# Stage D (expert combine, shared experts, output projection): eight tiles per loop round, four-deep buffers and a longer software pipeline

A Trainium2 kernel in raw Bass, reviewed for correctness before it was run.

## The reference

~~~python
import numpy as np
import jax
import jax.numpy as jnp
def _softmax(x, axis=-1):
    return jax.nn.softmax(x, axis=axis)
def _gelu(x):
    return jax.nn.gelu(x, approximate=True)
def _silu(x):
    return jax.nn.silu(x)
def _sigmoid(x):
    return jax.nn.sigmoid(x)
def _layernorm(x, axis=-1, eps=1e-05):
    m = jnp.mean(x, axis=axis, keepdims=True)
    v = jnp.var(x, axis=axis, keepdims=True)
    return (x - m) / jnp.sqrt(v + eps)
def _scatter_add(tgt, idx, src, axis=0):
    return tgt.at[idx].add(src)
def _segment_sum(src, seg, n):
    return jax.ops.segment_sum(src, seg, n)
kernel_name = 'mk_prb_d1_jaxref_r4_92c536'
def setup_inputs(seed: int=0):
    np.random.seed(seed)
    _w = jnp.asarray
    def _L0_attn_setup():
        import jax, jax.numpy as jnp
        import numpy as np
        EMBED_DIM = 256
        NUM_HEADS = 16
        HEAD_DIM = EMBED_DIM // NUM_HEADS
        ROPE_BASE = 10000.0
        def rotate_half(x):
            d = x.shape[-1] // 2
            x1, x2 = (x[..., :d], x[..., d:])
            return jnp.concatenate((-x2, x1), axis=-1)
        key = jax.random.key(seed)
        k_x, k_wqkv, k_bqkv, k_wo, k_bo = jax.random.split(key, 5)
        C = EMBED_DIM
        x = jax.random.normal(k_x, (4, 512, C), dtype=jnp.float32)
        s = 1.0 / np.sqrt(C)
        W_qkv = jax.random.uniform(k_wqkv, (C, 3 * C), minval=-s, maxval=s, dtype=jnp.float32)
        b_qkv = jax.random.uniform(k_bqkv, (3 * C,), minval=-s, maxval=s, dtype=jnp.float32)
        W_out = jax.random.uniform(k_wo, (C, C), minval=-s, maxval=s, dtype=jnp.float32)
        b_out = jax.random.uniform(k_bo, (C,), minval=-s, maxval=s, dtype=jnp.float32)
        return {'x': x, 'W_qkv': W_qkv, 'b_qkv': b_qkv, 'W_out': W_out, 'b_out': b_out}
    _L0_attn_in = _L0_attn_setup()
    def _L0_ffn_setup():
        import jax, jax.numpy as jnp
        import numpy as np
        B, S, H = (2, 256, 256)
        E, F = (16, 128)
        G, TOPK_G, TOPK = (4, 2, 4)
        N_SHARED = 2
        ROUTE_SCALE = 1.0
        FS = N_SHARED * F
        def _gate(x, w_gate):
            T = x.shape[0]
            scores = jax.nn.sigmoid(x @ w_gate.T)
            sv = scores.reshape(T, G, E // G)
            group_scores = jax.lax.top_k(sv, 2)[0].sum(-1)
            top_groups = jax.lax.top_k(group_scores, TOPK_G)[1]
            allowed = jnp.zeros((T, G), dtype=bool).at[jnp.arange(T)[:, None], top_groups].set(True)
            masked = jnp.where(allowed[:, :, None], sv, -jnp.inf).reshape(T, E)
            _, idx = jax.lax.top_k(masked, TOPK)
            w = jnp.take_along_axis(scores, idx, axis=1)
            w = w / (w.sum(-1, keepdims=True) + 1e-06) * ROUTE_SCALE
            return (w, idx)
        def _swiglu(x, w1, w3, w2):
            return jax.nn.silu(x @ w1.T) * (x @ w3.T) @ w2.T
        key = jax.random.key(seed)
        ks = jax.random.split(key, 8)
        scale = 0.02
        return {'hidden_states': jax.random.normal(ks[0], (B, S, H), dtype=jnp.float32), 'w_gate': jax.random.normal(ks[1], (E, H), dtype=jnp.float32) * scale, 'w1_e': jax.random.normal(ks[2], (E, F, H), dtype=jnp.float32) * scale, 'w3_e': jax.random.normal(ks[3], (E, F, H), dtype=jnp.float32) * scale, 'w2_e': jax.random.normal(ks[4], (E, H, F), dtype=jnp.float32) * scale, 'w1_s': jax.random.normal(ks[5], (FS, H), dtype=jnp.float32) * scale, 'w3_s': jax.random.normal(ks[6], (FS, H), dtype=jnp.float32) * scale, 'w2_s': jax.random.normal(ks[7], (H, FS), dtype=jnp.float32) * scale}
    _L0_ffn_in = _L0_ffn_setup()
    _d = {'L0_attn_x': _L0_attn_in['x'], 'L0_attn_W_qkv': _L0_attn_in['W_qkv'], 'L0_attn_b_qkv': _L0_attn_in['b_qkv'], 'L0_attn_W_out': _L0_attn_in['W_out'], 'L0_attn_b_out': _L0_attn_in['b_out'], 'L0_ffn_w_gate': _L0_ffn_in['w_gate'], 'L0_ffn_w1_e': _L0_ffn_in['w1_e'], 'L0_ffn_w3_e': _L0_ffn_in['w3_e'], 'L0_ffn_w2_e': _L0_ffn_in['w2_e'], 'L0_ffn_w1_s': _L0_ffn_in['w1_s'], 'L0_ffn_w3_s': _L0_ffn_in['w3_s'], 'L0_ffn_w2_s': _L0_ffn_in['w2_s']}
    _x0 = _d['L0_attn_x']
    _d['L0_attn_x'] = jax.random.normal(jax.random.fold_in(jax.random.key(seed), 1), (4, 1024, 256), dtype=_x0.dtype)
    del _x0
    return _d
def reference(L0_attn_x, L0_attn_W_qkv, L0_attn_b_qkv, L0_attn_W_out, L0_attn_b_out, L0_ffn_w_gate, L0_ffn_w1_e, L0_ffn_w3_e, L0_ffn_w2_e, L0_ffn_w1_s, L0_ffn_w3_s, L0_ffn_w2_s):
    def _L0_attn_ref(x, W_qkv, b_qkv, W_out, b_out):
        import jax, jax.numpy as jnp
        import numpy as np
        EMBED_DIM = 256
        NUM_HEADS = 16
        HEAD_DIM = EMBED_DIM // NUM_HEADS
        ROPE_BASE = 10000.0
        def rotate_half(x):
            d = x.shape[-1] // 2
            x1, x2 = (x[..., :d], x[..., d:])
            return jnp.concatenate((-x2, x1), axis=-1)
        B, T, C = x.shape
        H, Dh = (NUM_HEADS, HEAD_DIM)
        qkv = (x @ W_qkv + b_qkv).reshape(B, T, 3, H, Dh).transpose(2, 0, 3, 1, 4)
        q, k, v = (qkv[0], qkv[1], qkv[2])
        inv_freq = 1.0 / ROPE_BASE ** (jnp.arange(0, Dh, 2, dtype=jnp.float32) / Dh)
        freqs = jnp.arange(T, dtype=jnp.float32)[:, None] * inv_freq[None, :]
        emb = jnp.concatenate((freqs, freqs), axis=-1)
        cos, sin = (jnp.cos(emb), jnp.sin(emb))
        q = q * cos + rotate_half(q) * sin
        k = k * cos + rotate_half(k) * sin
        scale = 1.0 / np.sqrt(Dh)
        attn = jax.nn.softmax(jnp.einsum('bhqd,bhkd->bhqk', q, k) * scale, axis=-1)
        out = jnp.einsum('bhqk,bhkd->bhqd', attn, v)
        out = out.transpose(0, 2, 1, 3).reshape(B, T, C)
        return out @ W_out + b_out
    def _L0_ffn_ref(hidden_states, w_gate, w1_e, w3_e, w2_e, w1_s, w3_s, w2_s):
        import jax, jax.numpy as jnp
        import numpy as np
        B, S, H = (2, 256, 256)
        E, F = (16, 128)
        G, TOPK_G, TOPK = (4, 2, 4)
        N_SHARED = 2
        ROUTE_SCALE = 1.0
        FS = N_SHARED * F
        def _gate(x, w_gate):
            T = x.shape[0]
            scores = jax.nn.sigmoid(x @ w_gate.T)
            sv = scores.reshape(T, G, E // G)
            group_scores = jax.lax.top_k(sv, 2)[0].sum(-1)
            top_groups = jax.lax.top_k(group_scores, TOPK_G)[1]
            allowed = jnp.zeros((T, G), dtype=bool).at[jnp.arange(T)[:, None], top_groups].set(True)
            masked = jnp.where(allowed[:, :, None], sv, -jnp.inf).reshape(T, E)
            _, idx = jax.lax.top_k(masked, TOPK)
            w = jnp.take_along_axis(scores, idx, axis=1)
            w = w / (w.sum(-1, keepdims=True) + 1e-06) * ROUTE_SCALE
            return (w, idx)
        def _swiglu(x, w1, w3, w2):
            return jax.nn.silu(x @ w1.T) * (x @ w3.T) @ w2.T
        shape = hidden_states.shape
        x = hidden_states.reshape(-1, H)
        weights, idx = _gate(x, w_gate)
        combine = (jax.nn.one_hot(idx, E, dtype=x.dtype) * weights[..., None]).sum(1)
        g = jax.nn.silu(jnp.einsum('th,efh->tef', x, w1_e))
        u = jnp.einsum('th,efh->tef', x, w3_e)
        routed = jnp.einsum('tef,ehf,te->th', g * u, w2_e, combine)
        shared = _swiglu(x, w1_s, w3_s, w2_s)
        return (routed + shared).reshape(shape)
    x = L0_attn_x
    xn = _layernorm(x, axis=-1)
    x = x + _L0_attn_ref(xn, L0_attn_W_qkv, L0_attn_b_qkv, L0_attn_W_out, L0_attn_b_out) + _L0_ffn_ref(xn, L0_ffn_w_gate, L0_ffn_w1_e, L0_ffn_w3_e, L0_ffn_w2_e, L0_ffn_w1_s, L0_ffn_w3_s, L0_ffn_w2_s)
    return x
_drawn_inputs = setup_inputs
def setup_inputs(seed=0):
    import zlib
    import numpy as np
    out = dict(_drawn_inputs(seed))
    spreads = {}
    factors = {'L0_attn_W_qkv': 5.048,
     'L0_ffn_w_gate': 8.0,
     'L0_ffn_w1_e': 8.0,
     'L0_ffn_w3_e': 8.0,
     'L0_ffn_w2_e': 8.0,
     'L0_ffn_w1_s': 3.383,
     'L0_ffn_w3_s': 3.348,
     'L0_ffn_w2_s': 3.351,
     'L0_attn_b_qkv': 3.683,
     'L0_attn_b_out': 7.065}
    for name, (base, spread) in spreads.items():
        noise = np.random.default_rng([zlib.crc32(name.encode()), seed]).standard_normal(out[name].shape)
        drawn = base * np.exp(spread * noise) if base else spread * noise
        out[name] = jnp.asarray(drawn.astype(out[name].dtype))
    for name, factor in factors.items():
        out[name] = (out[name] * factor).astype(out[name].dtype)
    return out
~~~

## The kernel before

This version passed the check below.

Parts that the change does not touch are left out, as marked.

~~~python
from contextlib import ExitStack
import numpy as np
import concourse.bass as bass
from concourse import mybir
F32 = mybir.dt.float32
BF16 = mybir.dt.bfloat16
I32, U32 = mybir.dt.int32, mybir.dt.uint32
ALU = mybir.AluOpType
ACT = mybir.ActivationFunctionType
AX = mybir.AxisListType
P = 128
B, T, C = 4, 1024, 256
N = B * T
H, D = 16, 16
NT = N // P
TPB = T // P
CC = C // P
E, F = 16, 128
NS = 2
G, TOPG, TOPK = 4, 2, 4
NX = N * TOPK // P + E
EPS = 1e-5
ROPE_BASE = 10000.0
HG = 4
NG = B * H // HG
GR = HG * D
QH = T // 2
VW = D + 1
Q_PART = [0, 0, 0, 1, 1, 2]
K_PART = [0, 1, 2, 0, 1, 0]
TERMS = len(Q_PART)
KR = TERMS * D
MR = 3
SCALE = D ** -0.5
def need(eng, sem, n):
    if isinstance(n, int) and n <= 0:
        return
    eng.wait_ge(sem, n)
def wait_alone(eng, sem, n, passed):
    eng.wait_ge(sem, n)
    eng.sem_inc(passed, 1)
class Chain:
    def __init__(self, eng, sem, passed=None):
        self.eng, self.sem, self.passed, self.base, self.n = eng, sem, passed, 0, 0
    def link(self, ins):
        self.n += 1
        ins.then_inc(self.sem, 1)
        self.follow(self.passed)
    def link_alone(self, ins, passed):
        self.n += 1
        ins.then_inc(self.sem, 1)
        self.follow(passed)
    def follow(self, passed):
        if passed is None:
            self.eng.wait_ge(self.sem, self.base + self.n)
        else:
            wait_alone(self.eng, self.sem, self.base + self.n, passed)
def rounds(eng, n, emit):
    emit(0)
    with eng.Fori(1, n) as j:
        emit(j)
def steps(eng, n, per, total, work):
    deepest = max(lag for lag, _ in work)
    def round_(j, count=per):
# ... lines 65 to 74 left out
def stage_a(nc, x, w_qkvg, b_qkv, rope, s_q, s_k, s_v, s_xn, keep):
    W = 3 * C + E
    with ExitStack() as ctx:
        sb = lambda n, s, d=F32: ctx.enter_context(nc.sbuf_tensor(n, s, d))
        ps = lambda n, s: ctx.enter_context(nc.psum_tensor(n, s, F32))
        sem = lambda n: ctx.enter_context(nc.semaphore(n))
# ... lines 81 to 134 left out
        TURN, PROJ, BACK, SPLIT = 1, 2, 4, 5
        @block.sync
        def _(sp):
# ... lines 138 to 146 left out
            def store_xn(k, t, b):
                sp.wait_ge(xn_ok, k + 1)
                sp.dma_start(s_xn[bass.ds(k * P, P), :], xn[:, t % 2, :]).then_inc(xn_out[t % 2], 16)
            def store_v(k, t, b):
                sp.wait_ge(vs_ok, k + 1)
                sp.dma_start(s_v[bass.ds(k * P, P), :, :], vst[:, t % 2, :, :]).then_inc(v_out[t % 2], 16)
            def store_parts(k, t, b):
                if t % 4 != 3:
# ... lines 155 to 274 left out
        def _(act):
# ... lines 276 to 278 left out
            def turn(k, t, b):
                act.wait_ge(xT_ok, k + 1)
                need(act, vg_ok, k - 1)
                nc.scalar.activation(xt[:, t % 2, :, :], pT[t % 2][:, 0:C].rearrange("p (c n) -> p c n", c=CC),
                                     ACT.Copy).then_inc(xt_ok, 1)
            def take(k, t, b):
                act.wait_ge(qk_ok, k + 1)
                need(act, qr_ok, k - 1)
                nc.scalar.activation(qks[:, t % 2, :], pQ[t % 2][:, :], ACT.Copy).then_inc(qks_ok, 1)
                act.wait_ge(vg_ok, k + 1)
                need(act, v_out[t % 2], (b * TPB // 2 + t // 2) * 16)
# ... lines 290 to 307 left out
            def part2(k, t, b):
                act.wait_ge(r1_ok, k + 1)
                c0 = (t % 4) * P
                nc.scalar.activation(stg[:, t // 4, 1, :, c0:c0 + P], r1[:, t % 2, :, :], ACT.Copy).then_inc(p2_ok, 1)
            steps(act, B, TPB, NT, [(BACK, part1), (TURN, turn), (SPLIT, part2), (PROJ, take)])
            act.wait_ge(pre_ok, 2)
            nc.scalar.activation(keep["pre"][:].rearrange("p n e -> p (n e)"), pQ[0][:, :], ACT.Copy)
            nc.scalar.activation(keep["tot"][:], pQ[1][:, 0:E], ACT.Copy).then_inc(keep_ok, 1)
        @block.tensor
        def _(pe):
# ... lines 318 to 321 left out
            def turn(k, t, b):
                pe.wait_ge(xn_ok, k + 1)
                need(pe, xt_ok, k - 1)
                for c in range(CC):
                    mm = pe.transpose(pT[t % 2][:, c * P:(c + 1) * P], xn[:, t % 2, c * P:(c + 1) * P], ident[:])
                mm.then_inc(xT_ok, 1)
            def project(k, t, b):
                pe.wait_ge(xt_ok, k + 1)
                need(pe, qks_ok, k - 1)
                pe.matmul(pQ[t % 2][:, :], ones3[:], bias3[:, 0:2 * C], start=True, stop=False)
                for c in range(CC):
                    mm = pe.matmul(pQ[t % 2][:, :], xt[:, t % 2, c, :], wsb[:, c, 0:2 * C],
                                   start=False, stop=(c == CC - 1))
                mm.then_inc(qk_ok, 1)
                need(pe, lg_ok, k - 1)
                pe.matmul(pV[t % 2][:, 0:C + E], ones3[:], bias3[:, 2 * C:W], start=True, stop=False)
                for c in range(CC):
                    mm = pe.matmul(pV[t % 2][:, 0:C + E], xt[:, t % 2, c, :], wsb[:, c, 2 * C:W],
                                   start=False, stop=(c == CC - 1))
                mm.then_inc(vg_ok, 1)
            def back(k, t, b):
                pe.wait_ge(qr_ok, k + 1)
                need(pe, r1_ok, k - 1)
                for blk in range(4):
                    mm = pe.transpose(pR[t % 2][:, blk * P:(blk + 1) * P], qr[:, t % 2, blk * P:(blk + 1) * P],
                                      ident[:])
                mm.then_inc(qrT_ok, 1)
            steps(pe, B, TPB, NT, [(BACK, back), (TURN, turn), (PROJ, project)])
            pe.wait_ge(mats_ok, 2)
# ... lines 351 to 354 left out
            for n in range(NT - 1):
                rest_n = NT - 1 - n
                mm = pe.matmul(pre[:, n + 1:NT, :], ones[:], sel[:, n:n + 1, :].to_broadcast([P, rest_n, E]),
                               start=False, stop=True, skip_group_check=True)
            mm.then_inc(pre_ok, 1)
            pe.wait_ge(cnt_ok, 1)
            pe.matmul(pQ[1][:, 0:E], ones[:], cnt[:], start=True, stop=True).then_inc(pre_ok, 1)
ROUTE_LINKS = 51
def route(nc, dve, own, gb, keep, b, piece, ex_ok, ex_used, sel_ok, passed):
    v = nc.vector
    tt = lambda o, x, y, op: own.link(v.tensor_tensor(o, x, y, op))
# ... lines 366 to 406 left out
    if piece == 5:
# ... lines 408 to 410 left out
        tt(gb["a"][:], gb["a"][:], gb["bq"][:], ALU.add)
        v.tensor_copy(keep["sel"][:, rows, :], gb["a"][:]).then_inc(sel_ok, 1)
    if piece == 6:
        running_count(v, own, gb, "a")
# ... lines 415 to 432 left out
QUADS = 16
KC = T // P
LOAD = 16 * 9
AHEAD = 22
SWITCH = (32 - AHEAD) // 2
# ... lines 438 to 457 left out
def plan_offsets(nc, own, plan, nt_ok, sums_ok):
    g = nc.gpsimd
    wait_alone(own.eng, nt_ok, 1, own.passed)
    for sh, src, dst in ((1, "nt", "c0"), (2, "c0", "c1"), (4, "c1", "c0"), (8, "c0", "c1")):
        own.link(g.tensor_copy(plan[dst][:, 0:sh], plan[src][:, 0:sh]))
# ... lines 463 to 482 left out
Q_RUNS = [(0, 1, 3), (1, 1, 2), (2, 1, 1)]
K_RUNS = [(0, 3, 1), (0, 2, 1), (0, 1, 1)]
def stage_b(nc, s_q, s_k, s_v, s_o, s_idx, w13, w2, w_out, b_out, keep):
    with ExitStack() as ctx:
        sb = lambda n, s, d=F32: ctx.enter_context(nc.sbuf_tensor(n, s, d))
        sem = lambda n: ctx.enter_context(nc.semaphore(n))
# ... lines 489 to 501 left out
        pm = [ctx.enter_context(nc.psum_tensor(f"pm{i}", [P, 2, 512], F32)) for i in range(2)]
        pst = [ctx.enter_context(nc.psum_tensor(f"pst{i}", [P, 512], F32)) for i in range(2)]
        po = [ctx.enter_context(nc.psum_tensor(f"po{i}", [P, 512], F32)) for i in range(2)]
# ... lines 505 to 527 left out
        FIRST = AHEAD + 1
        FIRST_ROWS = 18
        before = [sum(len(uses(i)) for i in range(k)) for k in range(QUADS + 1)]
        PER = before[QUADS]
# ... lines 532 to 534 left out
        def _(sp):
# ... lines 536 to 547 left out
            def load_v(buf, j, gg):
                sp.dma_start(vt[buf][:, :, :],
                             s_v[bass.ds((j // 2) * T, T), bass.ds((j % 2) * 2 * HG + gg * HG, HG), :]
                             .rearrange("(n p) h w -> p n (h w)", p=P)).then_inc(v_in[buf], 16)
            def rows(use, half, buf):
                sp.wait_ge(mx_free, use + 1)
                sp.dma_start(qt[buf][KR:KR + MR, half, :, :], mrow[:, half, :]).then_inc(mrow_in[half], 16)
# ... lines 555 to 594 left out
        def _(pool):
# ... lines 596 to 605 left out
            def split(n, half, last_use):
                own.base, own.n = start + n * 4, 0
                wait_alone(pool, mx_free, last_use + 1, passed)
                own.link(nc.gpsimd.tensor_scalar(mp[:, half, 0, :], mx[:, half, :], -1.0, 0.0, ALU.mult, ALU.add))
                own.link(nc.gpsimd.tensor_tensor(mrest[:], mx[:, half, :], mp[:, half, 0, :], ALU.add))
# ... lines 611 to 613 left out
            def send(n, sl, uses):
                if not (isinstance(uses, int) and uses == 0):
                    wait_alone(pool, plan_out[sl], 64 * uses, passed)
                nc.gpsimd.tensor_copy(plan["slot"][:, sl, :], keep["where"][:, bass.ds(n * TOPK, TOPK)])\
                    .then_inc(slot_ok, 1)
                nc.gpsimd.tensor_copy(plan["data"][:, sl:sl + 1], plan["tok"][:, bass.ds(n, 1)]).then_inc(slot_ok, 1)
                wait_alone(pool, slot_ok, 2 * (n + 1), passed)
                for k in range(TOPK):
                    pool.indirect_dma_start(
                        out=s_idx, out_offset=bass.IndirectOffsetOnAxis(ap=plan["slot"][:, sl, k:k + 1], axis=0),
                        in_=plan["data"][:, sl:sl + 1], in_offset=None).then_inc(plan_out[sl], 16)
            split(0, 0, 15)
            plan_offsets(nc, planned, plan, nt_ok, sums_ok)
            def body(j):
                for gg in range(2):
                    g = j * 2 + gg
                    for half in (1, 0):
# ... lines 631 to 636 left out
                        elif i == 1:
                            wait_alone(pool, zero_out, 16, passed)
                        else:
                            for n in (2 * i - 4, 2 * i - 3):
                                send(n, n % 2, n // 2)
            rounds(pool, NG // 2, body)
            for i in range(2):
                wait_alone(pool, plan_out[i], 64 * NT // 2, passed)
        @block.scalar
        def _(act):
# ... lines 647 to 660 left out
            def take_o(u, half):
                act.wait_ge(pv_ok, 8 * (u + 1))
                nc.scalar.activation(osb[:, :], po[half][:, :], ACT.Copy).then_inc(osb_ok, 1)
            act.wait_ge(po_ok, 1)
            rounds(act, NG // 2, body)
            take_o(2 * NG - 1, 1)
        @block.vector
        def _(dve):
# ... lines 669 to 671 left out
            nc.vector.memset(po[1][:, :], 0.0).then_inc(po_ok, 1)
            def maximum(use, slot, half, col):
                dve.wait_ge(mx_full, use + 1)
                nc.vector.tensor_reduce(mx[:, half, col:col + 1], pm[slot][:, :, :].rearrange("p a n -> p (a n)"),
                                        AX.X, ALU.max).then_inc(mx_free, 1)
            def maxrows(use, slot, half, sent):
                dve.wait_ge(mx_full, use + 1)
                need(dve, mrow_in[half], 16 * sent)
                nc.vector.tensor_copy(mrow[:, half, :], pm[slot][0:48, 0, 0:P]).then_inc(mx_free, 1)
            def normalise(use, slot, half, u, outs):
                dve.wait_ge(mx_full, use + 1)
                o = pm[slot][:, 0, :].rearrange("p (m w) -> p m w", w=32)
# ... lines 684 to 720 left out
            rounds(dve, NG // 2, body)
            normalise(FIRST + NG * PER, (FIRST + NG * PER) % 2, 1, 2 * NG - 1, NG - 1)
        @block.tensor
        def _(pe):
            def scores_max(buf, task, slot, use):
                for kk in range(2):
                    max_half(buf, task, slot, use, kk)
            def max_half(buf, task, slot, use, kk):
                half, h, qi = task // 16, task % 16 // 4, task % 4
                if kk == 0:
                    need(pe, mx_free, use - 1)
                mm = pe.matmul(pm[slot][:, kk, :], qt[buf][0:KR, half, h, qi * P:(qi + 1) * P],
                               kt[buf][0:KR, h, kk * 512:(kk + 1) * 512], start=True, stop=True)
                if kk == 1:
                    mm.then_inc(mx_full, 1)
            def turn_rows(slot, use, half, n):
                need(pe, mx_free, use - 1)
                pe.wait_ge(mp_ok, n + 1)
                pe.matmul(pm[slot][0:48, 0, 0:P], mp[:, half, :, :].rearrange("p a c -> p (a c)"), identb[:],
                          start=True, stop=True).then_inc(mx_full, 1)
            def turn_out(slot, use, u):
                need(pe, mx_free, use - 1)
                pe.wait_ge(osb_ok, u + 1)
                for n in range(4):
                    mm = pe.transpose(pm[slot][:, 0, n * P:(n + 1) * P], osb[:, n * P:(n + 1) * P], ident[:])
                mm.then_inc(mx_full, 1)
            def scores(buf, half, kc, h, s):
                need(pe, exp_ok, s - 1)
# ... lines 749 to 751 left out
            def pv(buf, k, q, u):
# ... lines 753 to 755 left out
                for h in range(HG):
                    mm = pe.matmul(po[k // 8][32 * h:32 * h + VW, :], vt[buf][:, k % 8, h * VW:(h + 1) * VW],
                                   pr[:, (k % 2) * 4 + h, :], start=(k % 8 == 0), stop=(k % 8 == 7),
                                   tile_position=(0, 32 * h))
                mm.then_inc(pv_ok, 1)
            pe.wait_ge(id_ok, 2)
            pe.wait_ge(row1_ok, 2)
# ... lines 763 to 769 left out
            def body(j):
                for gg in range(2):
                    g = j * 2 + gg
                    for k in range(QUADS):
# ... lines 774 to 792 left out
                        scores(gg, half, kc, 3, 4 * q + 3)
                        if not (isinstance(q, int) and q == 0):
                            pb, pk = (gg, k - 1) if k else (1 - gg, QUADS - 1)
                            pv(pb, pk, q - 1, 2 * g + pk // 8 if k else 2 * g - 1)
                        if len(us) == 3:
                            if us[2] == "out":
                                u = 2 * g + k // 8 - 1
                                if isinstance(u, int) and u < 0:
                                    need(pe, mx_free, place(g, k, 2) - 1)
                                    pe.matmul(pm[slots[2]][:, 0, 0:P], identb[:], identb[:], start=True,
# ... lines 803 to 809 left out
            pv(1, QUADS - 1, NG * QUADS - 1, 2 * NG - 1)
            end = FIRST + NG * PER
            turn_out(end % 2, end, 2 * NG - 1)
def stage_c(nc, s_xn, s_idx, s_y, keep):
    PER, HALF = 8, 4
    with ExitStack() as ctx:
        sb = lambda n, s, d=F32: ctx.enter_context(nc.sbuf_tensor(n, s, d))
        sem = lambda n: ctx.enter_context(nc.semaphore(n))
        w13, w2, eid = keep["w13"], keep["w2"], keep["eid"]
        idf = sb("idf", [NX // 2, 2, P])
        idx = sb("idx", [P, NX], U32)
        slot = sb("slot_c", [P, 2, HALF], U32)
        xg = sb("xg", [P, PER, C])
        xt = sb("xt_c", [P, 2, CC, P])
        sg = sb("sg_c", [P, 2, F])
# ... lines 825 to 828 left out
        pT, pG, pH, pY = ([ctx.enter_context(nc.psum_tensor(f"c_{n}{i}", [P, 512], F32)) for i in range(2)]
                          for n in ("pT", "pG", "pH", "pY"))
        id_ok, idf_in, idT_ok, idx_ok, slot_ok = (sem("c_" + n) for n in ("id_ok", "idf_in", "idT_ok", "idx_ok", "slot_ok"))
        g_in = [sem(f"g_in{i}") for i in range(PER)]
        y_out = [sem(f"yc_out{i}") for i in range(4)]
        xT_ok, xt_ok, gu_ok, sg_ok, hb_ok, hT_ok, ht_ok, yy_ok, ys_ok = (
            sem("c_" + n) for n in ("xT_ok", "xt_ok", "gu_ok", "sg_ok", "hb_ok", "hT_ok", "ht_ok", "yy_ok", "ys_ok"))
        pool_own, passed = sem("pool_own_c"), sem("passed_c")
        block = ctx.enter_context(nc.Block())
        UP, HT, DOWN = 1, 3, 4
        @block.sync
        def _(sp):
            sp.dma_start(idf[:], s_idx.rearrange("(q a p) o -> a q (p o)", q=2, p=P)).then_inc(idf_in, 16)
            def store(k, t, j):
                sp.wait_ge(ys_ok, k + 1)
                sp.dma_start(s_y[bass.ds(k * P, P), :], ys[:, t % 4, :]).then_inc(y_out[t % 4], 16)
            steps(sp, NX // PER, PER, NX, [(DOWN, store)])
            for i in range(4):
                sp.wait_ge(y_out[i], 16 * NX // 4)
        @block.gpsimd
        def _(pool):
# ... lines 850 to 854 left out
            def gather(k, t, j):
                half = t // HALF
                if t % HALF == 0:
                    if not isinstance(j, int):
                        for i in range(HALF):
                            wait_alone(pool, g_in[t + i], 16 * j, passed)
                    nc.gpsimd.tensor_copy(slot[:, half, :], idx[:, bass.ds(k, HALF)]).then_inc(slot_ok, 1)
                    wait_alone(pool, slot_ok, 2 * j + half + 1, passed)
                if not isinstance(j, int):
                    wait_alone(pool, xT_ok, k - PER + 1, passed)
                pool.indirect_dma_start(
                    out=xg[:, t, :], out_offset=None, in_=s_xn,
                    in_offset=bass.IndirectOffsetOnAxis(ap=slot[:, half, t % HALF:t % HALF + 1], axis=0))\
                    .then_inc(g_in[t], 16)
            steps(pool, NX // PER, PER, NX, [(0, gather)])
        @block.scalar
        def _(act):
            def turned(k, t, j):
                act.wait_ge(xT_ok, k + 1)
                need(act, gu_ok, k - 1)
                nc.scalar.activation(xt[:, t % 2, :, :], pT[t % 2][:, 0:C].rearrange("p (c n) -> p c n", c=CC),
                                     ACT.Copy).then_inc(xt_ok, 1)
            def silu(k, t, j):
                act.wait_ge(gu_ok, k + 1)
                need(act, hb_ok, k - 1)
                nc.scalar.activation(sg[:, t % 2, :], pG[t % 2][:, 0:F], ACT.Silu).then_inc(sg_ok, 1)
            steps(act, NX // PER, PER, NX, [(0, turned), (UP, silu)])
        @block.vector
        def _(dve):
            dve.wait_ge(idT_ok, 2)
            for q in range(2):
                last = nc.vector.tensor_copy(idx[:, q * NX // 2:(q + 1) * NX // 2], pT[q][:, 0:NX // 2])
            last.then_inc(idx_ok, 1)
            def output(k, t, j):
                dve.wait_ge(yy_ok, k + 1)
                need(dve, y_out[t % 4], (2 * j + t // 4) * 16)
                nc.vector.tensor_copy(ys[:, t % 4, :], pY[t % 2][:, 0:C]).then_inc(ys_ok, 1)
            def turned(k, t, j):
                dve.wait_ge(hT_ok, k + 1)
                need(dve, yy_ok, k - 1)
                nc.vector.tensor_copy(ht[:, t % 2, :], pH[t % 2][:, 0:P]).then_inc(ht_ok, 1)
            def gated(k, t, j):
                dve.wait_ge(sg_ok, k + 1)
                need(dve, hT_ok, k - 1)
                nc.vector.tensor_tensor(hb[:, t % 2, :], pG[t % 2][:, F:2 * F], sg[:, t % 2, :], ALU.mult)\
                    .then_inc(hb_ok, 1)
            steps(dve, NX // PER, PER, NX, [(DOWN, output), (HT, turned), (UP, gated)])
        @block.tensor
        def _(pe):
            pe.wait_ge(id_ok, 1)
            pe.wait_ge(keep["w_in"], 64)
            pe.wait_ge(idf_in, 16)
            for q in range(2):
                pe.transpose(pT[q][:, 0:NX // 2], idf[:, q, :], ident[0:NX // 2, 0:NX // 2]).then_inc(idT_ok, 1)
            pe.wait_ge(idx_ok, 1)
            LOOK = 4
            expert = [pe.alloc_register(f"expert{t}") for t in range(PER)]
            def look_up(k, t, j):
                if t % LOOK == 0:
                    pe.load(expert[t:t + LOOK], eid[0:1, bass.ds(k, LOOK)])
            def chosen(t):
                return bass.ds(pe.snap(expert[t], min_val=0, max_val=E - 1), 1)
            def turn(k, t, j):
                pe.wait_ge(g_in[t], 16 * (j + 1))
                need(pe, xt_ok, k - 1)
                for c in range(CC):
                    mm = pe.transpose(pT[t % 2][:, c * P:(c + 1) * P], xg[:, t, c * P:(c + 1) * P], ident[:])
                mm.then_inc(xT_ok, 1)
            def up(k, t, j):
                pe.wait_ge(xt_ok, k + 1)
                need(pe, hb_ok, k - 1)
                for c in range(CC):
                    mm = pe.matmul(pG[t % 2][:, 0:2 * F], xt[:, t % 2, c, :],
                                   w13[:, c, chosen(t), :].rearrange("p a n -> p (a n)"),
                                   start=(c == 0), stop=(c == CC - 1))
                mm.then_inc(gu_ok, 1)
            def turn_h(k, t, j):
                pe.wait_ge(hb_ok, k + 1)
                need(pe, ht_ok, k - 1)
                pe.transpose(pH[t % 2][:, 0:P], hb[:, t % 2, :], ident[:]).then_inc(hT_ok, 1)
            def down(k, t, j):
                pe.wait_ge(ht_ok, k + 1)
                need(pe, ys_ok, k - 1)
                pe.matmul(pY[t % 2][:, 0:C], ht[:, t % 2, :],
                          w2[:, chosen(t), :].rearrange("p a n -> p (a n)"),
                          start=True, stop=True).then_inc(yy_ok, 1)
            steps(pe, NX // PER, PER, NX, [(0, look_up), (0, turn), (DOWN, down), (HT, turn_h), (UP, up)])
def stage_d(nc, x, s_xn, s_o, s_y, out, keep):
    PER = 4
    with ExitStack() as ctx:
        sb = lambda n, s, d=F32: ctx.enter_context(nc.sbuf_tensor(n, s, d))
        sem = lambda n: ctx.enter_context(nc.semaphore(n))
        w13, w2, wo, bo = keep["w13"], keep["w2"], keep["w_out"], keep["b_out"]
        xr = sb("xr", [P, PER, C])
        xo = sb("xo", [P, PER, 2, C])
        xot = sb("xot", [P, PER, 4, P])
        slot = sb("slot_d", [P, 2, TOPK], U32)
        yg = sb("yg", [P, 2, TOPK, C])
        acc = sb("acc", [P, 2, C])
        sg = sb("sg_d", [P, 2, NS, F])
        hb = sb("hb_d", [P, 2, NS, F])
        ht = sb("ht_d", [P, 2, NS, P])
        ys = sb("ys_d", [P, 2, C])
        ident = sb("ident_d", [P, P])
        pT, pG, pH, pA = ([ctx.enter_context(nc.psum_tensor(f"d_{n}{i}", [P, 512], F32)) for i in range(2)]
                          for n in ("pT", "pG", "pH", "pA"))
        in_ok = [sem(f"in_ok{i}") for i in range(PER)]
        yg_in = [sem(f"yg_in{i}") for i in range(2)]
        y_out = [sem(f"yd_out{i}") for i in range(2)]
        id_ok, slot_ok, xT_ok, xt_ok, gu_ok, sg_ok, hb_ok, hT_ok, ht_ok, pa_ok, acc_ok, ys_ok = (
            sem("d_" + n) for n in ("id_ok", "slot_ok", "xT_ok", "xt_ok", "gu_ok", "sg_ok", "hb_ok", "hT_ok", "ht_ok",
                                    "pa_ok", "acc_ok", "ys_ok"))
        pool_own, dve_own, passed = sem("pool_own_d"), sem("dve_own_d"), sem("passed_d")
        block = ctx.enter_context(nc.Block())
        xd = x.rearrange("b t c -> (b t) c")
        od = out.rearrange("b t c -> (b t) c")
        UP, HT, DOWN = 1, 2, 3
        @block.sync
        def _(sp):
            def load(k, t, j):
                need(sp, pa_ok, k - PER + 1)
                need(sp, acc_ok, k - PER + 1)
                rows = bass.ds(k * P, P)
                sp.dma_start(xr[:, t, :], xd[rows, :]).then_inc(in_ok[t], 16)
                sp.dma_start(xo[:, t, 0, :], s_xn[rows, :]).then_inc(in_ok[t], 16)
                sp.dma_start(xo[:, t, 1, :], s_o[rows, :]).then_inc(in_ok[t], 16)
            def store(k, t, j):
                sp.wait_ge(ys_ok, k + 1)
                sp.dma_start(od[bass.ds(k * P, P), :], ys[:, t % 2, :]).then_inc(y_out[t % 2], 16)
            steps(sp, NT // PER, PER, NT, [(0, load), (DOWN + 1, store)])
            for i in range(2):
                sp.wait_ge(y_out[i], 16 * NT // 2)
        @block.gpsimd
        def _(pool):
            own = Chain(pool, pool_own)
            own.link(nc.gpsimd.memset(ident[:], 0.0))
            nc.gpsimd.affine_select(out=ident[:], in_=ident[:], compare_op=ALU.not_equal, fill=1.0, base=0,
                                    pattern=[[-1, P]], channel_multiplier=1).then_inc(id_ok, 1)
            def gather(k, t, j):
                if not (isinstance(k, int) and k < 2):
                    wait_alone(pool, acc_ok, k - 1, passed)
                nc.gpsimd.tensor_copy(slot[:, t % 2, :], keep["where"][:, bass.ds(k * TOPK, TOPK)]).then_inc(slot_ok, 1)
                wait_alone(pool, slot_ok, k + 1, passed)
                for n in range(TOPK):
                    pool.indirect_dma_start(
                        out=yg[:, t % 2, n, :], out_offset=None, in_=s_y,
                        in_offset=bass.IndirectOffsetOnAxis(ap=slot[:, t % 2, n:n + 1], axis=0))\
                        .then_inc(yg_in[t % 2], 16)
            steps(pool, NT // PER, PER, NT, [(0, gather)])
        @block.scalar
        def _(act):
            def turned(k, t, j):
                act.wait_ge(xT_ok, k + 1)
                need(act, pa_ok, k - PER + 1)
                nc.scalar.activation(xot[:, t, :, :], pT[t % 2][:, :].rearrange("p (k n) -> p k n", k=4), ACT.Copy)\
                    .then_inc(xt_ok, 1)
            def silu(k, t, j):
                act.wait_ge(gu_ok, k + 1)
                need(act, hb_ok, k - 1)
                nc.scalar.activation(sg[:, t % 2, :, :],
                                     pG[t % 2][:, :].rearrange("p (s g f) -> p s g f", s=NS, g=2)[:, :, 0, :], ACT.Silu)\
                    .then_inc(sg_ok, 1)
            steps(act, NT // PER, PER, NT, [(0, turned), (UP, silu)])
        @block.vector
        def _(dve):
            own = Chain(dve, dve_own)
            v = nc.vector
            def output(k, t, j):
                dve.wait_ge(pa_ok, k + 1)
                dve.wait_ge(acc_ok, k + 1)
                need(dve, y_out[t % 2], (2 * j + t // 2) * 16)
                v.tensor_tensor(ys[:, t % 2, :], pA[t % 2][:, 0:C], acc[:, t % 2, :], ALU.add).then_inc(ys_ok, 1)
            def turned(k, t, j):
                dve.wait_ge(hT_ok, k + 1)
                need(dve, pa_ok, k - 1)
                v.tensor_copy(ht[:, t % 2, :, :], pH[t % 2][:, 0:NS * P].rearrange("p (s n) -> p s n", s=NS))\
                    .then_inc(ht_ok, 1)
            def gated(k, t, j):
                dve.wait_ge(sg_ok, k + 1)
                need(dve, hT_ok, k - 1)
                v.tensor_tensor(hb[:, t % 2, :, :],
                                pG[t % 2][:, :].rearrange("p (s g f) -> p s g f", s=NS, g=2)[:, :, 1, :],
                                sg[:, t % 2, :, :], ALU.mult).then_inc(hb_ok, 1)
            def combine(k, t, j):
                own.base, own.n = k * TOPK, 0
                dve.wait_ge(in_ok[t], 48 * (j + 1))
                need(dve, ys_ok, k - 1)
                own.link(v.tensor_tensor(acc[:, t % 2, :], xr[:, t, :], bo[:], ALU.add))
                dve.wait_ge(yg_in[t % 2], 64 * (2 * j + t // 2 + 1))
                for n in range(TOPK):
                    w = keep["wk"][:, bass.ds(k, 1), n:n + 1].rearrange("p a b -> p (a b)")
                    ins = v.scalar_tensor_tensor(out=acc[:, t % 2, :], in0=yg[:, t % 2, n, :], scalar=w,
                                                 in1=acc[:, t % 2, :], op0=ALU.mult, op1=ALU.add)
                    if n < TOPK - 1:
                        own.link(ins)
                ins.then_inc(acc_ok, 1)
            steps(dve, NT // PER, PER, NT, [(DOWN, output), (HT, turned), (UP, gated), (HT, combine)])
        @block.tensor
        def _(pe):
            pe.wait_ge(id_ok, 1)
            def turn(k, t, j):
                pe.wait_ge(in_ok[t], 48 * (j + 1))
                need(pe, xt_ok, k - 1)
                for n in range(4):
                    mm = pe.transpose(pT[t % 2][:, n * P:(n + 1) * P], xo[:, t, n // 2, (n % 2) * P:(n % 2 + 1) * P],
                                      ident[:])
                mm.then_inc(xT_ok, 1)
            def up(k, t, j):
                pe.wait_ge(xt_ok, k + 1)
                need(pe, hb_ok, k - 1)
                for c in range(CC):
                    mm = pe.matmul(pG[t % 2][:, :], xot[:, t, c, :],
                                   w13[:, c, E:E + NS, :].rearrange("p s n -> p (s n)"),
                                   start=(c == 0), stop=(c == CC - 1))
                mm.then_inc(gu_ok, 1)
            def turn_h(k, t, j):
                pe.wait_ge(hb_ok, k + 1)
                need(pe, ht_ok, k - 1)
                for n in range(NS):
                    mm = pe.transpose(pH[t % 2][:, n * P:(n + 1) * P], hb[:, t % 2, n, :], ident[:])
                mm.then_inc(hT_ok, 1)
            def down(k, t, j):
                pe.wait_ge(ht_ok, k + 1)
                need(pe, ys_ok, k - 1)
                for c in range(CC):
                    pe.matmul(pA[t % 2][:, 0:C], xot[:, t, 2 + c, :], wo[:, c, :], start=(c == 0), stop=False)
                for n in range(NS):
                    mm = pe.matmul(pA[t % 2][:, 0:C], ht[:, t % 2, n, :], w2[:, E + n, :], start=False,
                                   stop=(n == NS - 1))
                mm.then_inc(pa_ok, 1)
            steps(pe, NT // PER, PER, NT, [(0, turn), (DOWN, down), (HT, turn_h), (UP, up)])
def program(nc, x, w_qkvg, b_qkv, rope, w13, w2, w_out, b_out, out):
    s_q = nc.dram_tensor("s_q", [2, B, 3, D, H, QH], BF16).ap()
    s_k = nc.dram_tensor("s_k", [B, 3, D, H, T], BF16).ap()
    s_v = nc.dram_tensor("s_v", [N, H, VW], F32).ap()
    s_xn = nc.dram_tensor("s_xn", [N, C], F32).ap()
    s_o = nc.dram_tensor("s_o", [N, C], F32).ap()
    s_idx = nc.dram_tensor("s_idx", [NX * P, 1], F32).ap()
    s_y = nc.dram_tensor("s_y", [NX * P, C], F32).ap()
    with ExitStack() as ctx:
        sb = lambda n, shape, d=F32: ctx.enter_context(nc.sbuf_tensor(n, shape, d))
        keep = dict(
            sel=sb("sel", [P, NT, E], BF16),
            mk=sb("mk", [P, NT, TOPK, E]),
            wk=sb("wk", [P, NT, TOPK]),
            pre=sb("pre", [P, NT, E]),
            tot=sb("tot", [P, E]),
            cntf=sb("cntf", [P, E]),
            where=sb("where", [P, NT * TOPK], U32),
            eid=sb("eid", [1, NX], I32),
            w13=sb("w13s", [P, CC, E + NS, 2 * F]), w2=sb("w2s", [P, E + NS, C]),
            w_out=sb("wos", [P, CC, C]), b_out=sb("bos", [P, C]),
            w_in=ctx.enter_context(nc.semaphore("w_in_c")))
        stage_a(nc, x, w_qkvg, b_qkv, rope, s_q, s_k, s_v, s_xn, keep)
        stage_b(nc, s_q, s_k, s_v, s_o, s_idx, w13, w2, w_out, b_out, keep)
        stage_c(nc, s_xn, s_idx, s_y, keep)
        stage_d(nc, x, s_xn, s_o, s_y, out, keep)
def rope_table():
    inv = (1.0 / ROPE_BASE ** (np.arange(0, D, 2, dtype=np.float32) / np.float32(D))).astype(np.float32)
    angle = (np.arange(T, dtype=np.float32)[:, None] * inv[None, :]).astype(np.float64)
    cos, sin = np.cos(angle), np.sin(angle)
    return np.stack([np.concatenate([cos, cos], 1), np.concatenate([-sin, sin], 1)], 1).astype(np.float32)
def kernel(L0_attn_x, L0_attn_W_qkv, L0_attn_b_qkv, L0_attn_W_out, L0_attn_b_out, L0_ffn_w_gate, L0_ffn_w1_e,
           L0_ffn_w3_e, L0_ffn_w2_e, L0_ffn_w1_s, L0_ffn_w3_s, L0_ffn_w2_s):
    import concourse.bacc as bacc
    from concourse.bass_utils import run_bass_kernel_spmd
    a = lambda v: np.ascontiguousarray(v)
    up = lambda e, s: np.concatenate([np.asarray(e), np.asarray(s).reshape(NS, F, C)], 0).transpose(2, 0, 1)
    arrays = {
        "x": a(L0_attn_x),
        "w_qkvg": a(np.concatenate([np.asarray(L0_attn_W_qkv), np.asarray(L0_ffn_w_gate).T], 1)),
# ... lines 1126 to 1132 left out
    }
    nc = bacc.Bacc("TRN2", target_bir_lowering=False, num_devices=1)
    aps = {n: nc.dram_tensor(n, v.shape, mybir.dt.from_np(v.dtype), kind="ExternalInput").ap()
           for n, v in arrays.items()}
    out = nc.dram_tensor("out", [B, T, C], F32, kind="ExternalOutput").ap()
# ... lines 1138 to 1140 left out
~~~

## The change

The change aims to hide the latency of the indirect gathers and of the cross-engine hand-offs in the last stage. Each loop round covers eight tiles instead of four, and the gathered expert rows and their slot indices get four buffers instead of two. The lags between the pipeline steps grow: transposing the gated activations moves to lag 3, the weighted sum gets its own name `SUM` at lag 3, and the output projection moves to lag 5. Buffer indices become `t % BUF`, and a helper `used(t, j, n)` supplies the number of earlier uses for the semaphore waits.

~~~diff
--- before.py
+++ after.py
@@ -939,46 +939,47 @@
                           w2[:, chosen(t), :].rearrange("p a n -> p (a n)"),
                           start=True, stop=True).then_inc(yy_ok, 1)
             steps(pe, NX // PER, PER, NX, [(0, look_up), (0, turn), (DOWN, down), (HT, turn_h), (UP, up)])
 def stage_d(nc, x, s_xn, s_o, s_y, out, keep):
-    PER = 4
+    PER, BUF = 8, 4
+    used = lambda t, j, n: j * PER // n + t // n
     with ExitStack() as ctx:
         sb = lambda n, s, d=F32: ctx.enter_context(nc.sbuf_tensor(n, s, d))
         sem = lambda n: ctx.enter_context(nc.semaphore(n))
         w13, w2, wo, bo = keep["w13"], keep["w2"], keep["w_out"], keep["b_out"]
-        xr = sb("xr", [P, PER, C])
-        xo = sb("xo", [P, PER, 2, C])
-        xot = sb("xot", [P, PER, 4, P])
-        slot = sb("slot_d", [P, 2, TOPK], U32)
-        yg = sb("yg", [P, 2, TOPK, C])
+        xr = sb("xr", [P, BUF, C])
+        xo = sb("xo", [P, BUF, 2, C])
+        xot = sb("xot", [P, BUF, 4, P])
+        slot = sb("slot_d", [P, BUF, TOPK], U32)
+        yg = sb("yg", [P, BUF, TOPK, C])
         acc = sb("acc", [P, 2, C])
         sg = sb("sg_d", [P, 2, NS, F])
         hb = sb("hb_d", [P, 2, NS, F])
         ht = sb("ht_d", [P, 2, NS, P])
         ys = sb("ys_d", [P, 2, C])
         ident = sb("ident_d", [P, P])
         pT, pG, pH, pA = ([ctx.enter_context(nc.psum_tensor(f"d_{n}{i}", [P, 512], F32)) for i in range(2)]
                           for n in ("pT", "pG", "pH", "pA"))
-        in_ok = [sem(f"in_ok{i}") for i in range(PER)]
-        yg_in = [sem(f"yg_in{i}") for i in range(2)]
+        in_ok = [sem(f"in_ok{i}") for i in range(BUF)]
+        yg_in = [sem(f"yg_in{i}") for i in range(BUF)]
         y_out = [sem(f"yd_out{i}") for i in range(2)]
         id_ok, slot_ok, xT_ok, xt_ok, gu_ok, sg_ok, hb_ok, hT_ok, ht_ok, pa_ok, acc_ok, ys_ok = (
             sem("d_" + n) for n in ("id_ok", "slot_ok", "xT_ok", "xt_ok", "gu_ok", "sg_ok", "hb_ok", "hT_ok", "ht_ok",
                                     "pa_ok", "acc_ok", "ys_ok"))
         pool_own, dve_own, passed = sem("pool_own_d"), sem("dve_own_d"), sem("passed_d")
         block = ctx.enter_context(nc.Block())
         xd = x.rearrange("b t c -> (b t) c")
         od = out.rearrange("b t c -> (b t) c")
-        UP, HT, DOWN = 1, 2, 3
+        UP, HT, SUM, DOWN = 1, 3, 3, 5
         @block.sync
         def _(sp):
             def load(k, t, j):
-                need(sp, pa_ok, k - PER + 1)
-                need(sp, acc_ok, k - PER + 1)
+                need(sp, pa_ok, k - BUF + 1)
+                need(sp, acc_ok, k - BUF + 1)
                 rows = bass.ds(k * P, P)
-                sp.dma_start(xr[:, t, :], xd[rows, :]).then_inc(in_ok[t], 16)
-                sp.dma_start(xo[:, t, 0, :], s_xn[rows, :]).then_inc(in_ok[t], 16)
-                sp.dma_start(xo[:, t, 1, :], s_o[rows, :]).then_inc(in_ok[t], 16)
+                sp.dma_start(xr[:, t % BUF, :], xd[rows, :]).then_inc(in_ok[t % BUF], 16)
+                sp.dma_start(xo[:, t % BUF, 0, :], s_xn[rows, :]).then_inc(in_ok[t % BUF], 16)
+                sp.dma_start(xo[:, t % BUF, 1, :], s_o[rows, :]).then_inc(in_ok[t % BUF], 16)
             def store(k, t, j):
                 sp.wait_ge(ys_ok, k + 1)
                 sp.dma_start(od[bass.ds(k * P, P), :], ys[:, t % 2, :]).then_inc(y_out[t % 2], 16)
             steps(sp, NT // PER, PER, NT, [(0, load), (DOWN + 1, store)])
@@ -990,24 +991,24 @@
             own.link(nc.gpsimd.memset(ident[:], 0.0))
             nc.gpsimd.affine_select(out=ident[:], in_=ident[:], compare_op=ALU.not_equal, fill=1.0, base=0,
                                     pattern=[[-1, P]], channel_multiplier=1).then_inc(id_ok, 1)
             def gather(k, t, j):
-                if not (isinstance(k, int) and k < 2):
-                    wait_alone(pool, acc_ok, k - 1, passed)
-                nc.gpsimd.tensor_copy(slot[:, t % 2, :], keep["where"][:, bass.ds(k * TOPK, TOPK)]).then_inc(slot_ok, 1)
+                if not (isinstance(k, int) and k < BUF):
+                    wait_alone(pool, acc_ok, k - BUF + 1, passed)
+                nc.gpsimd.tensor_copy(slot[:, t % BUF, :], keep["where"][:, bass.ds(k * TOPK, TOPK)]).then_inc(slot_ok, 1)
                 wait_alone(pool, slot_ok, k + 1, passed)
                 for n in range(TOPK):
                     pool.indirect_dma_start(
-                        out=yg[:, t % 2, n, :], out_offset=None, in_=s_y,
-                        in_offset=bass.IndirectOffsetOnAxis(ap=slot[:, t % 2, n:n + 1], axis=0))\
-                        .then_inc(yg_in[t % 2], 16)
+                        out=yg[:, t % BUF, n, :], out_offset=None, in_=s_y,
+                        in_offset=bass.IndirectOffsetOnAxis(ap=slot[:, t % BUF, n:n + 1], axis=0))\
+                        .then_inc(yg_in[t % BUF], 16)
             steps(pool, NT // PER, PER, NT, [(0, gather)])
         @block.scalar
         def _(act):
             def turned(k, t, j):
                 act.wait_ge(xT_ok, k + 1)
-                need(act, pa_ok, k - PER + 1)
-                nc.scalar.activation(xot[:, t, :, :], pT[t % 2][:, :].rearrange("p (k n) -> p k n", k=4), ACT.Copy)\
+                need(act, pa_ok, k - BUF + 1)
+                nc.scalar.activation(xot[:, t % BUF, :, :], pT[t % 2][:, :].rearrange("p (k n) -> p k n", k=4), ACT.Copy)\
                     .then_inc(xt_ok, 1)
             def silu(k, t, j):
                 act.wait_ge(gu_ok, k + 1)
                 need(act, hb_ok, k - 1)
@@ -1021,9 +1022,9 @@
             v = nc.vector
             def output(k, t, j):
                 dve.wait_ge(pa_ok, k + 1)
                 dve.wait_ge(acc_ok, k + 1)
-                need(dve, y_out[t % 2], (2 * j + t // 2) * 16)
+                need(dve, y_out[t % 2], used(t, j, 2) * 16)
                 v.tensor_tensor(ys[:, t % 2, :], pA[t % 2][:, 0:C], acc[:, t % 2, :], ALU.add).then_inc(ys_ok, 1)
             def turned(k, t, j):
                 dve.wait_ge(hT_ok, k + 1)
                 need(dve, pa_ok, k - 1)
@@ -1036,35 +1037,35 @@
                                 pG[t % 2][:, :].rearrange("p (s g f) -> p s g f", s=NS, g=2)[:, :, 1, :],
                                 sg[:, t % 2, :, :], ALU.mult).then_inc(hb_ok, 1)
             def combine(k, t, j):
                 own.base, own.n = k * TOPK, 0
-                dve.wait_ge(in_ok[t], 48 * (j + 1))
+                dve.wait_ge(in_ok[t % BUF], 48 * (used(t, j, BUF) + 1))
                 need(dve, ys_ok, k - 1)
-                own.link(v.tensor_tensor(acc[:, t % 2, :], xr[:, t, :], bo[:], ALU.add))
-                dve.wait_ge(yg_in[t % 2], 64 * (2 * j + t // 2 + 1))
+                own.link(v.tensor_tensor(acc[:, t % 2, :], xr[:, t % BUF, :], bo[:], ALU.add))
+                dve.wait_ge(yg_in[t % BUF], 64 * (used(t, j, BUF) + 1))
                 for n in range(TOPK):
                     w = keep["wk"][:, bass.ds(k, 1), n:n + 1].rearrange("p a b -> p (a b)")
-                    ins = v.scalar_tensor_tensor(out=acc[:, t % 2, :], in0=yg[:, t % 2, n, :], scalar=w,
+                    ins = v.scalar_tensor_tensor(out=acc[:, t % 2, :], in0=yg[:, t % BUF, n, :], scalar=w,
                                                  in1=acc[:, t % 2, :], op0=ALU.mult, op1=ALU.add)
                     if n < TOPK - 1:
                         own.link(ins)
                 ins.then_inc(acc_ok, 1)
-            steps(dve, NT // PER, PER, NT, [(DOWN, output), (HT, turned), (UP, gated), (HT, combine)])
+            steps(dve, NT // PER, PER, NT, [(DOWN, output), (HT, turned), (UP, gated), (SUM, combine)])
         @block.tensor
         def _(pe):
             pe.wait_ge(id_ok, 1)
             def turn(k, t, j):
-                pe.wait_ge(in_ok[t], 48 * (j + 1))
+                pe.wait_ge(in_ok[t % BUF], 48 * (used(t, j, BUF) + 1))
                 need(pe, xt_ok, k - 1)
                 for n in range(4):
-                    mm = pe.transpose(pT[t % 2][:, n * P:(n + 1) * P], xo[:, t, n // 2, (n % 2) * P:(n % 2 + 1) * P],
+                    mm = pe.transpose(pT[t % 2][:, n * P:(n + 1) * P], xo[:, t % BUF, n // 2, (n % 2) * P:(n % 2 + 1) * P],
                                       ident[:])
                 mm.then_inc(xT_ok, 1)
             def up(k, t, j):
                 pe.wait_ge(xt_ok, k + 1)
                 need(pe, hb_ok, k - 1)
                 for c in range(CC):
-                    mm = pe.matmul(pG[t % 2][:, :], xot[:, t, c, :],
+                    mm = pe.matmul(pG[t % 2][:, :], xot[:, t % BUF, c, :],
                                    w13[:, c, E:E + NS, :].rearrange("p s n -> p (s n)"),
                                    start=(c == 0), stop=(c == CC - 1))
                 mm.then_inc(gu_ok, 1)
             def turn_h(k, t, j):
@@ -1076,9 +1077,9 @@
             def down(k, t, j):
                 pe.wait_ge(ht_ok, k + 1)
                 need(pe, ys_ok, k - 1)
                 for c in range(CC):
-                    pe.matmul(pA[t % 2][:, 0:C], xot[:, t, 2 + c, :], wo[:, c, :], start=(c == 0), stop=False)
+                    pe.matmul(pA[t % 2][:, 0:C], xot[:, t % BUF, 2 + c, :], wo[:, c, :], start=(c == 0), stop=False)
                 for n in range(NS):
                     mm = pe.matmul(pA[t % 2][:, 0:C], ht[:, t % 2, n, :], w2[:, E + n, :], start=False,
                                    stop=(n == NS - 1))
                 mm.then_inc(pa_ok, 1)
~~~

## The check

The check is the build for the chip, then a run in the instruction-level simulator with its race detector on. The run must end, and the outputs must be finite and agree with the reference within bounds. The ways it can end:

A. it passes
B. a data race: two accesses to the same memory (SBUF, PSUM or DRAM) that nothing orders, a PSUM bank conflict among them
C. a semaphore race: a wait that different increments can meet, or an increment or clear that is not ordered with a wait and can change what the wait sees
D. deadlock or hang: instructions wait on each other for ever, whether the build finds the cycle, the simulator stops, or the run times out
E. NaN or inf turns up in an output or on the way
F. wrong values: finite, but they differ from the reference by more than the check allows
G. a read of memory that was never written or still holds another tile's data, or an access out of bounds
H. the build refuses the kernel: no space, an operand or instruction that the hardware rules do not allow, or a check of the builder such as low-precision accumulation
I. the chip stops the program with an error

## The review, before the run

The body of `steps` is not shown. Its calls fix its meaning: at step s, an entry `(lag, f)` runs tile s - lag. The order on each engine at step s is then:
- SP: load(s), store(s-6).
- Pool: gather(s).
- PE: turn(s), down(s-5), turn_h(s-3), up(s-1).
- ACT: turned(s), silu(s-1).
- DVE: output(s-5), turned(s-3), gated(s-1), combine(s-3).

**Input buffers `xr`, `xo` (highest risk).** These have four slots. load(k) waits with `need(sp, pa_ok, k - BUF + 1)`, so it needs down(k-4). `pa_ok` comes only from `mm.then_inc(pa_ok, 1)` at the end of `down`.
- Before the change DOWN was 3, so down(k-4) ran at PE step k-1, ahead of turn(k).
- With DOWN = 5 it runs at PE step k+1, after turn(k).

With numbers:
- load(0) to load(3) pass, because their wait counts are not positive.
- load(4) waits for `pa_ok >= 1`, which down(0) supplies at PE step 5.
- At PE step 4, turn(4) waits for `in_ok[0] >= 48 * (used(4, 0, 4) + 1)` = 96. load(0) gave 48, and the other 48 come only from load(4).
- PE therefore stops at turn(4) and never reaches down(0). SP stops at load(4).

The order of entries inside a step does not help, because turn(4) belongs to step 4 and down(0) to step 5. No other instruction increments `pa_ok` or `in_ok[0]`. The other engines then run dry behind PE. This is the place that deserves the least trust.

`xo` is read only by `turn`, so waiting on `xT_ok` would protect it without the cycle. `acc_ok` already protects `xr`.

**`xot`, four slots.** ACT turned(k) waits for `pa_ok >= k-3`, which is down(k-4) at PE step k+1. Ahead of that, turn(k+1) needs only turned(k-1) from ACT, and up(k) comes after down(k-4). This wait alone would not close a cycle.

**`acc`, two slots.** combine(k) waits for `ys_ok >= k-1`, which is output(k-2). Both fall in DVE step k+3 and `output` is listed first. Safe.

**`ht`, `hb`, `sg`, PSUM pairs.**
- turned(k) on DVE needs down(k-2). That is at PE step k+3, listed before turn_h(k).
- gated(k) needs turn_h(k-2), at PE step k+1 before up(k).
- up(k) needs gated(k-2), at DVE step k-1.
- down(k) needs output(k-2), at DVE step k+3, two steps earlier.

All are safe.

**`yg`, `slot`.** gather(k) from k = 4 waits for `acc_ok >= k-3`. combine(k-4) has then read its rows, so the earlier gathers have landed. Four DMAs of 16 match `64 * (used(t, j, BUF) + 1)`. Safe.

**Shared DMA semaphores.** A later load on `in_ok[t % BUF]` is issued only after turn and combine of the earlier tile, so different increments cannot meet one wait. On `y_out`, `used(t, j, 2)` gives 4j + t//2, which matches the stores; the final count of 16 * 16 also matches.

**Expressions.** `j * PER // n` has the form of stage A's `b * TPB // 2 + t // 2`, so the builder accepts it.

**Space.** `yg` grows from 8 to 16 KiB per partition. Stage D takes about 46 KiB and `keep` about 70 KiB, well inside SBUF. PSUM is unchanged at eight banks.

**Numerics, shapes, uninitialised reads.** The arithmetic and its order per tile are unchanged. Each slot is filled before its reader's wait passes.

Chances: A 2%, B 1%, C 1%, D 93%, E 0%, F 1%, G 1%, H 1%, I 0%.

Forecast: D

## The result

The version deadlocked.

~~~text
DeadlockException: Deadlock detected!
simulate(): machine quiescent with 6 timeline(s) still parked — deadlock:
  core 0 I-7716: parked on SemWait { wait: SyncWait { sync_type: semaphore, id: 224, ant_name: Some("d_pa_ok"), wait_mode: sem_ge_imm, wait_value: Some(1), wait_reg: None }, receive_overhead_ns: 0 }
  core 0 I-8013: parked on SemWait { wait: SyncWait { sync_type: semaphore, id: 225, ant_name: Some("d_acc_ok"), wait_mode: sem_ge_imm, wait_value: Some(2), wait_reg: None }, receive_overhead_ns: 8 }
  core 0 I-8296: parked on SemWait { wait: SyncWait { sync_type: semaphore, id: 217, ant_name: Some("d_xT_ok"), wait_mode: sem_ge_imm, wait_value: Some(5), wait_reg: None }, receive_overhead_ns: 4 }
  core 0 I-8424: parked on SemWait { wait: SyncWait { sync_type: semaphore, id: 222, ant_name: Some("d_hT_ok"), wait_mode: sem_ge_imm, wait_value: Some(2), wait_reg: None }, receive_overhead_ns: 7 }
  core 0 I-8426: parked on DeviceAcquire { device: Engine { engine: DVE, component: WAIT_STAGE }, role: OTHER, parts: DeviceParts { mask: 65535, mode: 0 } }
  core 0 I-9073: parked on SemWait { wait: SyncWait { sync_type: semaphore, id: 205, ant_name: Some("in_ok0"), wait_mode: sem_ge_imm, wait_value: Some(96), wait_reg: None }, receive_overhead_ns: 12 }
  Core 0: PE waits for SP, SP waits for PE.
  The program has branches, so an instruction said to be still to come may never run.
  Core 0: PE is stuck at I-9073 (EventSemaphore, just before kernel.py:1060): in_ok0 (Sem205) is 48 and must be >= 96. SP I-7717 (DMACopy, kernel.py:979) would add 16, but comes 1 instruction after I-7716, where SP is stuck; 8 more instructions would add to it.
  Core 0: SP is stuck at I-7716 (EventSemaphore, just before kernel.py:979): d_pa_ok (Sem224) is 0 and must be >= 1. PE I-9095 (Matmult, kernel.py:1083) would add 1, but comes 18 instructions after I-9073, where PE is stuck; 15 more instructions would add to it.
  Core 0: ACT is stuck at I-8296 (EventSemaphore, just before kernel.py:1010): d_xT_ok (Sem217) is 4 and must be >= 5. PE I-9077 (Matmult, kernel.py:1060) would add 1, but comes 4 instructions after I-9073, where PE is stuck; 11 more instructions would add to it.
  Core 0: PL is stuck at I-8013 (EventSemaphore, just before kernel.py:997): d_acc_ok (Sem225) is 1 and must be >= 2. DVE I-8438 (TensorScalarPtr, kernel.py:1047) would add 1, but comes 8 instructions after I-8424, where DVE is stuck; 14 more instructions would add to it.
[cut]
~~~

## The repair

A later version passed the same check. Against the failing version:

~~~diff
--- before.py
+++ after.py
@@ -963,23 +963,23 @@
         yg_in = [sem(f"yg_in{i}") for i in range(BUF)]
         y_out = [sem(f"yd_out{i}") for i in range(2)]
         id_ok, slot_ok, xT_ok, xt_ok, gu_ok, sg_ok, hb_ok, hT_ok, ht_ok, pa_ok, acc_ok, ys_ok = (
             sem("d_" + n) for n in ("id_ok", "slot_ok", "xT_ok", "xt_ok", "gu_ok", "sg_ok", "hb_ok", "hT_ok", "ht_ok",
                                     "pa_ok", "acc_ok", "ys_ok"))
         pool_own, dve_own, passed = sem("pool_own_d"), sem("dve_own_d"), sem("passed_d")
         block = ctx.enter_context(nc.Block())
         xd = x.rearrange("b t c -> (b t) c")
         od = out.rearrange("b t c -> (b t) c")
-        UP, HT, SUM, DOWN = 1, 3, 3, 5
+        UP, HT, SUM, DOWN = 1, 3, 3, 4
         @block.sync
         def _(sp):
             def load(k, t, j):
-                need(sp, pa_ok, k - BUF + 1)
+                need(sp, xT_ok, k - BUF + 1)
                 need(sp, acc_ok, k - BUF + 1)
                 rows = bass.ds(k * P, P)
                 sp.dma_start(xr[:, t % BUF, :], xd[rows, :]).then_inc(in_ok[t % BUF], 16)
                 sp.dma_start(xo[:, t % BUF, 0, :], s_xn[rows, :]).then_inc(in_ok[t % BUF], 16)
                 sp.dma_start(xo[:, t % BUF, 1, :], s_o[rows, :]).then_inc(in_ok[t % BUF], 16)
             def store(k, t, j):
                 sp.wait_ge(ys_ok, k + 1)
                 sp.dma_start(od[bass.ds(k * P, P), :], ys[:, t % 2, :]).then_inc(y_out[t % 2], 16)
             steps(sp, NT // PER, PER, NT, [(0, load), (DOWN + 1, store)])
~~~

## Which parts matter

Each of these was run through the same check:

- only the part of the repair at lines 972 to 972 (from `UP, HT, SUM, DOWN = 1, 3, 3, 5`) of the failing version: deadlocked, as before
- only the part of the repair at lines 976 to 976 (from `need(sp, pa_ok, k - BUF + 1)`) of the failing version: deadlocked, as before

## Why

**The fault.** `UP, HT, SUM, DOWN = 1, 3, 3, 5` moves `down` later, while `xo` and `xot` keep four slots (`BUF = 4`). Their refills still wait for `down` through `pa_ok`. The body of `steps` is left out. The account below takes a lag as "tile s - lag at step s, entries in listed order", which the tool's distances fit.

**The cycle the tool reports, in code order.**
- On PE, turn(4) is in step 4. down(0) is in step 5, after turn(5).
- On SP, load(4) first waits through `need(sp, pa_ok, k - BUF + 1)` for `pa_ok >= 1`, and then issues its three DMAs.
- turn(4) uses slot 0 for the second time and waits for 48 * (1 + 1) = 96 on `in_ok0`. load(0) gave 48.

So PE holds at turn(4) for load(4), and SP holds load(4) for down(0), which PE has not reached. The tool says the same: `in_ok0` is 48 and must be 96, `d_pa_ok` is 0 and must be 1, "PE waits for SP, SP waits for PE."

The tool puts the Matmult that raises `d_pa_ok` 18 instructions after the stuck wait. With the last wait before an instruction folded into it, that is turn(4) 4, turn_h(1) 2, up(3) 3, turn(5) 5 and down(0) 4.

The other engines follow:
- ACT waits in turned(4) for `d_xT_ok` 5.
- DVE waits in turned(1) for `d_hT_ok` 2.
- Pool waits in gather(5) for `d_acc_ok` 2.

In the version before, DOWN was 3. down(k-4) ran in step k-1, ahead of turn(k).

**Why the lag alone does not cure it.** With DOWN = 4, down(0) joins step 4, but `[(0, turn), (DOWN, down), ...]` still lists it after turn(4). SP and PE block each other as before. The run of that line alone deadlocked.

**Why the load's wait alone does not cure it.** `need(sp, xT_ok, k - BUF + 1)` frees load(4) once turn(0) and, through the `acc_ok` wait, combine(0) are done. With DOWN = 5 a second cycle remains:
- ACT step 4: turned(4) waits through `need(act, pa_ok, k - BUF + 1)` for down(0). silu(3) comes after it.
- PE step 5: turn(5) comes before down(0) and needs load(5).
- SP: load(5) needs `acc_ok >= 2`, which is combine(1).
- DVE step 4: gated(3) comes before combine(1) and needs silu(3).

So turned(4) waits for down(0), which sits behind turn(5). turn(5) waits for load(5), load(5) for combine(1), combine(1) sits behind gated(3), and gated(3) waits for silu(3), which sits behind turned(4). The run of that line alone deadlocked. Its message is not printed, so this cycle is derived from the code.

**Why both together work.** With DOWN = 4, down(0) is in step 4, behind turn(4). That needs load(4), hence turn(0) and combine(0). combine(0) is in DVE step 3 behind gated(2), and silu(2) is in ACT step 3, ahead of turned(4). Nothing in this chain waits for itself.

**A cure, not a silencing.** `xo` is read only by `turn`, and `xT_ok` counts its last transpose. `xr` is read only by `combine`, which `acc_ok` guards. `xot` keeps its `pa_ok` wait on ACT. The repair has only these two lines, and both are needed. The store lag `DOWN + 1` merely follows.

**Not settled.** Keeping DOWN = 5 with more slots for `xot` was not run.

## On a chip

The chip would hang too, because the cycle is made of semaphore waits and each engine's program order, with no checker rule involved. This rests on the code and on the Trainium skill's "Debugging Trainium Hangs", which lists an unsatisfiable set of semaphore waits as a cause of hangs. Such a run would end in the execution timeout; no chip run is shown.

## The review in hindsight

The review was right on the letter and on the cycle the tool prints. The step that decided it was placing down(k-4) at PE step k+1, after turn(k), and then comparing 96 against 48 for tile 4.

It has one real flaw. Of the `xot` wait it says "This wait alone would not close a cycle." The `xT_ok` wait it names for the load does cut the printed cycle, but the run of that load change alone deadlocked.

The `xot` check followed turn(k+1) only to ACT, "needs only turned(k-1) from ACT", and dropped its wait on load(k+1). That load needs combine(k-3) through `need(sp, acc_ok, k - BUF + 1)`. On DVE, `(UP, gated), (SUM, combine)` puts gated(k-1) ahead of it, and gated(k-1) needs silu(k-1). On ACT, `[(0, turned), (UP, silu)]` puts that behind turned(k). These lines were printed.

## What to carry to other kernels

When the lags of a software pipeline grow, compare each buffer's depth with the steps between its refill and the instruction that releases it. Here the four `xo` slots, refilled after `down` at lag 4 or 5, deadlocked, because the releasing instruction stood behind the one that needed the refill in the same engine's order. Check whether a refill waits for a step later than the buffer's last reader. After cutting one cycle, follow every other wait through all the engines, since in these runs each half of the repair alone still deadlocked.
